# A change to a kernel

A Trainium2 kernel in raw Bass. Each change is traced through the code before it is run; then its result is given, and at the end why.

## The inputs

The reference program's inputs, by name, type and shape:

~~~text
L0_attn_hidden_states: float32 [8, 256, 128]
L0_attn_in_proj_w: float32 [512, 128]
L0_attn_conv_w: float32 [256, 32, 4]
L0_attn_conv_b: float32 [256]
L0_attn_ln_g: float32 [256]
L0_attn_ln_b: float32 [256]
L0_attn_fc_w: float32 [128, 256]
L0_attn_fc_b: float32 [128]
L0_attn_cproj_w: float32 [256, 128]
L0_attn_cproj_b: float32 [256]
L0_attn_out_w: float32 [128, 256]
L0_ffn_gate_w: float32 [8, 128]
L0_ffn_w1: float32 [8, 128, 352]
L0_ffn_w2: float32 [8, 352, 128]
L0_ffn_w3: float32 [8, 128, 352]
L1_attn_Wqkv: float32 [128, 384]
L1_attn_bqkv: float32 [384]
L1_attn_Wout: float32 [128, 128]
L1_attn_bout: float32 [128]
L1_attn_omega: float32 [8, 32]
L1_ffn_w1_w: float32 [512, 128]
L1_ffn_w1_s: float32 [512]
L1_ffn_w2_w: float32 [512, 128]
L1_ffn_w2_s: float32 [512]
L1_ffn_h1_w: float32 [512, 512]
L1_ffn_h1_s: float32 [512]
L1_ffn_h2_w: float32 [512, 512]
L1_ffn_h2_s: float32 [512]
L1_ffn_w3_w: float32 [128, 512]
L1_ffn_w3_s: float32 [128]
~~~

## The kernel

This version passes the check below. Parts that the changes do not touch are left out, as marked.

~~~python
import numpy as np
import concourse.bass as bass
from concourse import mybir
from contextlib import ExitStack
P = 128
BATCHES, SEQ, D = 8, 256, 128
TOKENS = BATCHES * SEQ
TILES = SEQ // P
INNER, TAPS, GROUPS = 256, 4, 8
PAD = TAPS - 1
EXPERTS, TOP_K, HIDDEN = 8, 2, 352
HIDDEN_TILES = -(-HIDDEN // P)
SLOT_TILES = TOKENS * TOP_K // P + EXPERTS - 1
# ... lines 14 to 28 left out
REGION = TOKENS + P
ROWS = EXPERTS * REGION + DUMMY_TILES * P
HEADS, FEATS = 16, 32
HEAD_DIM = D // HEADS
GROUP_HEADS = P // FEATS
HEAD_GROUPS = HEADS // GROUP_HEADS
FF = 512
FF_TILES = FF // P
ATTENTION_STEPS, MLP_LAG = 12, 3
EARLY = 2
FLY = 3
# ... lines 40 to 48 left out
C_IDENT, C_BEFORE, C_KVMASK = 0, P, 2 * P
# ... lines 50 to 66 left out
def attention(step, first=0, end=ATTENTION_STEPS):
    for s in range(first, end):
        step(s)
def alone(engine, carrier):
    engine.sem_inc(carrier, 1)
def live(n, count):
    return not isinstance(n, int) or 0 <= n < count
def wait(engine, semaphore, value):
    if not isinstance(value, int) or value > 0:
        engine.wait_ge(semaphore, value)
def build(nc, A, out):
    fp32, f32r, bf16 = mybir.dt.float32, mybir.dt.float32r, mybir.dt.bfloat16
    u32, i32 = mybir.dt.uint32, mybir.dt.int32
    ALU, ACT, AX = mybir.AluOpType, mybir.ActivationFunctionType, mybir.AxisListType
    ctx = ExitStack()
    with ctx:
        def sb(name, shape, dt=fp32):
            return ctx.enter_context(nc.sbuf_tensor("sb_" + name, shape, dt))
        def sems(prefix, names):
            return {n: ctx.enter_context(nc.semaphore(f"{prefix}_{n}")) for n in names.split()}
# ... lines 87 to 89 left out
        ident = const[:, C_IDENT:C_IDENT + P]
# ... lines 91 to 102 left out
        w2 = sb("w2", [P, EXPERTS, HIDDEN_TILES, D])
        qk_w = sb("qk_w", [P, 2, P])
# ... lines 105 to 111 stand in the diff
        ff_s = sb("ff_s", [P, 4, FF_TILES])
        ff_out_s = sb("ff_out_s", [P, D])
# ... lines 114 to 117 left out
        before = sb("before", [P, P], bf16)
        ones_bf = sb("ones_bf", [P, P], bf16)
        ones = sb("ones", [P, FEATS])
# ... lines 121 to 129 left out
        mid_out = sb("mid_out", [P, D])
        w13_hi = sb("w13_hi", [P, EXPERTS, 2 * HIDDEN], f32r)
# ... lines 132 to 138 stand in the diff
        xT_hi, xT_lo = sb("xT_hi", [P, 2, PAD + SEQ], f32r), sb("xT_lo", [P, 2, PAD + SEQ], f32r)
        touched = sb("touched", [P, 1])
# ... lines 141 to 147 left out
        res = sb("res", [P, TILES * D])
        x1T = sb("x1T", [P, SEQ])
        stats = sb("stats", [P, TILES, 6])
        mv = sb("mv", [P, TILES, 2])
        veps = sb("veps", [P, TILES])
        rstd = sb("rstd", [P, TILES])
# ... lines 154 to 157 left out
        stats_h = sb("stats_h", [P, TILES, 6])
        mv_h = sb("mv_h", [P, TILES, 2])
        veps_h = sb("veps_h", [P, TILES])
        rstd_hs = sb("rstd_hs", [P, 2, TILES])
        rstd_h = rstd_hs[:, 0, :]
# ... lines 163 to 201 left out
        hid_room, hidT_room, act1_room, rows_in, f_res, ff_out = (stage[:, a:b] for a, b in zip(starts, starts[1:]))
# ... lines 203 to 208 left out
        hid, hidT = (r.rearrange("p (j f) -> p j f", j=FLY) for r in (hid_room, hidT_room))
# ... lines 210 to 213 left out
        x_kept = rows_by_k[:, :, :, 0, 0:D]
        kv_turned = hT[:, 0, 0, :]
        kvT = hT[:, 0, 1, 0:P].rearrange("p (g c) -> p g c", c=FEATS)
        sum1 = work[:, 0, 0:SEQ].rearrange("p (t d) -> p t d", d=D)
        res2_of = (res, work[:, 0, SEQ:])
        v_rooms = room(xT_in)[:, :, SEQ:].rearrange("p (n t) (g c) -> p n t g c", t=TILES, c=2 * FEATS)
        own_column = v_rooms[:, 0, 0, :, FEATS:]
        x2T = work[:, 1, SEQ:]
# ... lines 222 to 228 stand in the diff
        x3T_hi, x3T_lo = (over(w, 0, BATCHES, SEQ) for w in (w13_hi, w13_lo))
        a_hi, a_lo = (over(w, TOKENS, FF_TILES, SEQ) for w in (w13_hi, w13_lo))
# ... lines 231 to 237 stand in the diff
        f_last = room(xT_in)[:, :, 0:SEQ]
        f_out = work[:, 2, 0:TILES * D]
        odd = sb("odd", [P, 2 * FF_TILES + 1])
        odd_any = sb("odd_any", [P, 2 * FF_TILES + 1])
        odd_i = sb("odd_i", [FEATS, 1], i32)
# ... lines 243 to 250 stand in the diff
            return ps[:, bank + m % 2, m // 2 * SEQ:(m // 2 + 1) * SEQ]
        def second_bank(b, m):
            return ps[:, 4 + (m + 2) % 4, 0:SEQ] if isinstance(b, int) and b == 0 else half_bank(4, m)
        ld = sems("ld", "const bias front x_first x conv w13_a w13_b w2 att ff ff_h0 ff_h1")
        wt = sems("wt", "before memset hid_zero conv_mm front_hi front_lo fc_g conv_b3 cproj_bb small_mm small out_b3 zero_rows moe_hi moe_lo att_hi att_lo ff_hi ff_lo fi_hi fi_lo ff_out odd_any odd_mm odd_i")
        g0 = sems("g0", "x_hi x_lo front gate h mv rstd pre tr pre_tr hT fc mid out res"
# ... lines 257 to 259 left out
        carrier = sems("carrier", "dve pool")
        tb = sems("tb", "ends step ready rest")
        mo = sems("mo", "tr hi lo up act1 hid hid_tr hidT down out stored_ahead")
# ... lines 263 to 269 stand in the diff
        block = ctx.enter_context(nc.Block())
        def loaded(engine, table, first, count, most):
            return nc.values_load_multi_w_load_instructions(table[0:1, bass.ds(first, count)], engines=(engine,),
                                                            min_val=0, max_val=most, skip_runtime_bounds_check_because="the table is built within these bounds")[1]
        @block.sync
        def _(sp):
# ... lines 276 to 282 left out
            for half, sem in enumerate((ld["w13_a"], ld["w13_b"])):
                part = slice(half * EXPERTS // 2, (half + 1) * EXPERTS // 2)
                sp.dma_start(w13[:, part, :], A["w13"][:, part, :]).then_inc(sem, 16)
# ... lines 286 to 289 left out
            for tile, src in ((qk_b, "qk_b"), (wv, "wv"), (bv, "bv"), (wout, "wout"), (bout, "bout")):
# ... lines 291 to 304 left out
            def pads(first, count):
                end = loaded(mybir.EngineType.SP, ends, first, count, EXPERTS * REGION)
# ... lines 307 to 354 left out
        def _(pool):
# ... lines 356 to 393 left out
            def route_step(i):
# ... lines 395 to 398 left out
                if i == 6:
                    pool.wait_ge(wt["moe_lo"], EXPERTS)
                    pool.memset(hid[:, :, :], 0.0).then_inc(wt["hid_zero"], 1)
# ... lines 402 to 410 left out
            def split_qk(i):
                if i == 0:
                    pool.wait_ge(ld["att"], 16 * 7)
                    nc.gpsimd.tensor_copy(qk_hi[:, :, :], qk_w[:, :, :]).then_inc(wt["att_hi"], 1)
# ... lines 415 to 426 stand in the diff
                    nc.gpsimd.tensor_copy(fi_hi, ff_in).then_inc(wt["fi_hi"], 1)
                else:
                    pool.wait_ge(wt["fi_hi"], 1)
                    nc.gpsimd.tensor_tensor(fi_lo, ff_in, fi_hi.bitcast(fp32), ALU.subtract).then_inc(wt["fi_lo"], 1)
# ... lines 431 to 433 left out
            def split_bout(n):
                less = [const[:, C_SPLIT + k:C_SPLIT + k + 1] for k in range(3)]
                part, rest = b_part[:, 0:D], b_rest[:, 0:D]
# ... lines 437 to 439 left out
                elif n in (1, 4):
                    nc.gpsimd.tensor_scalar(part, bout3[:, :], less[n // 4], None, ALU.mult).then_inc(at["bout3"], 1)
                elif n in (2, 5):
                    nc.gpsimd.tensor_tensor(rest, bout[:, :] if n == 2 else rest, part, ALU.subtract).then_inc(at["bout3"], 1)
# ... lines 444 to 446 left out
                    nc.gpsimd.tensor_scalar(bout3[:, :], rest, less[2], None, ALU.mult).then_inc(at["bout3"], 1)
            def prepare(n):
# ... lines 449 to 455 stand in the diff
                    scaled_out()
                elif n < 14:
                    split_bout(n - 7)
            def store_answers(t):
                pool.wait_ge(mo["out"], t + 1 + max(0, 4 - t // 2))
                wait(pool, mo_out[t % FLY], 16 * ((t - AHEAD) // FLY))
                alone(pool, carrier["pool"])
                nc.gpsimd.indirect_dma_start(
                    answers[:, :], bass.IndirectOffsetOnAxis(ap=routed_row(t)[:, AT_DEST:AT_DEST + 1].bitcast(u32), axis=0),
                    routed_row(t)[:, 0:D], None).then_inc(mo["stored_ahead"] if t < AHEAD else mo_out[t % FLY], 16)
            def answers_sum(b):
                if live(b, BATCHES):
# ... lines 468 to 484 stand in the diff
            def x3_root(b):
                if live(b, BATCHES):
# ... lines 487 to 497 stand in the diff
                b = i - 3
                if live(b, BATCHES):
                    inverse_root(ff["mv"], ff["rstd"], b + 1, mv, veps, rstd, TILES)
                if live(i, BATCHES):
                    for m in range(FF_TILES // 2 if isinstance(i, int) and i in (1, BATCHES - 1) else FF_TILES):
                        pool.wait_ge(ff["a_hi"], FF_TILES * i + m + 1)
                        nc.gpsimd.tensor_tensor(a_lo[:, m, :], f_a[:, m, :], a_hi[:, m, :].bitcast(fp32), ALU.subtract).then_inc(ff["a_lo"], 1)
            for t in range(31):
                store_answers(t)
                if t >= AHEAD - 1:
                    prepare(t - AHEAD + 1)
# ... lines 509 to 516 stand in the diff
                x2_root(1)
# ... lines 518 to 523 stand in the diff
                for c in range(GROUP_HEADS):
# ... lines 525 to 541 stand in the diff
            mlp_rest(1)
            steps(pool, BATCHES, MLP_LAG, mlp_rest, ahead=1, first=EARLY)
        @block.scalar
        def _(act):
            act.dma_start(w_gate[:, :], A["w_gate"]).then_inc(ld["front"], 16)
            act.dma_start(const[:, :], A["const"]).then_inc(ld["const"], 16)
            act.dma_start(conv_b[:, :], A["conv_b"]).then_inc(ld["bias"], 16)
# ... lines 549 to 552 left out
            nc.scalar.activation(front_hi[:, TAPS, :], w_gate[:, :], ACT.Copy).then_inc(wt["front_hi"], 1)
            for t in range(2):
                act.wait_ge(wt["conv_mm"], t + 1)
                nc.scalar.activation(front_hi[:, 0:TAPS, t * P:(t + 1) * P],
                                     ps[:, t, :].rearrange("p (k o) -> p k o", o=P), ACT.Copy).then_inc(wt["front_hi"], 1)
            def high_part(b):
# ... lines 559 to 561 left out
                nc.scalar.activation(xT_hi[:, b % 2, :], xT_in[:, b, :], ACT.Copy).then_inc(g0["x_hi"], 1)
# ... lines 563 to 643 left out
            def expert_step(t):
# ... lines 645 to 647 left out
                if t in SPLIT_AT:
                    r = SPLIT_AT.index(t)
                    act.wait_ge(ld["ff_h0"] if r < FF_TILES else ld["ff_h1"], 16)
                    nc.scalar.activation(fh_hi[:, r, :], ff_h[r // FF_TILES][:, r % FF_TILES, :], ACT.Copy).then_inc(wt["ff_hi"], 1)
            for t in range(6, 39):
                expert_step(t)
# ... lines 654 to 699 stand in the diff
                    act.wait_ge(wt["ff_lo"], 2 * FF_TILES)
                    act.wait_ge(at["res"], BATCHES)
                    act.wait_ge(at["x2"], BATCHES)
                    act.wait_ge(at["lo"], BATCHES)
                    act.wait_ge(at["v_tok"], BATCHES)
# ... lines 705 to 740 left out
            biased_and_squared(0, 1)
            key_exps(0)
# ... lines 743 to 751 stand in the diff
            mlp_first(1, (2,))
# ... lines 753 to 767 left out
        def _(dve):
            V = nc.vector
            def by_tile(rows):
                return rows.rearrange("p (t d) -> p t d", d=D)
            def split(hi, lo, src, sem_hi, sem_lo, n):
# ... lines 773 to 785 left out
            def moments(src, stats_, mv_, tiles, width, sem, n):
                row_sums(src, stats_, tiles, width, sem)
                row_moments(stats_, mv_, tiles, sem, n)
            def normalise(dst, src, mv_, rstd_, tiles, width, sem):
                for t in range(tiles):
                    cols = slice(t * width, (t + 1) * width)
# ... lines 792 to 794 left out
            def normalise_rows(b, src, mv_, rstd_, sem):
                for t in range(TILES):
                    last = V.scalar_tensor_tensor(x_kept[:, b, t, :], src[:, t * D:(t + 1) * D], mv_[:, t, 0:1],
                                                  rstd_[:, t:t + 1].to_broadcast([P, D]), ALU.subtract, ALU.mult)
                last.then_inc(sem, 1)
            V.memset(earlier[:, :, :], 0.0).then_inc(wt["before"], 1)
            dve.wait_ge(ld["const"], 16)
            V.tensor_copy(before[:, :], const[:, C_BEFORE:C_BEFORE + P]).then_inc(wt["before"], 1)
# ... lines 803 to 811 left out
            V.tensor_copy(first_rows[:, :], const[:, C_ROW:C_ROW + max(PHASE_TILES)]).then_inc(wt["before"], 1)
# ... lines 813 to 983 left out
            def place(b):
# ... lines 985 to 1034 left out
            def scaled_product(b):
# ... lines 1036 to 1038 left out
                for t in range(TILES):
                    cols = slice(t * D, (t + 1) * D)
# ... lines 1041 to 1047 left out
                V.tensor_tensor(res_of[b % 2][:, 0:SEQ], ps[:, 7, 0:SEQ], x_in[:, b, :], ALU.add).then_inc(g0["res"], 1)
# ... lines 1049 to 1156 left out
            def expert_step(t):
# ... lines 1158 to 1160 left out
                if t - 1 in SPLIT_AT:
                    r = SPLIT_AT.index(t - 1)
                    dve.wait_ge(wt["ff_hi"], r + 1)
                    V.tensor_tensor(fh_lo[:, r, :], ff_h[r // FF_TILES][:, r % FF_TILES, :], fh_hi[:, r, :].bitcast(fp32),
                                    ALU.subtract).then_inc(wt["ff_lo"], 1)
# ... lines 1166 to 1174 left out
            def odd_weights():
                dve.wait_ge(wt["odd_any"], 2 * FF_TILES + 1)
                V.tensor_scalar(odd_any[:, :], odd[:, :], 0.0, None, ALU.not_equal).then_inc(wt["odd_any"], 1)
# ... lines 1178 to 1196 stand in the diff
                    moments(res2_of[b % 2], stats_of[b % 2], mv_of[b % 2], TILES, D, at["mv"], b + 1)
            def x2_norm(b):
                if live(b, BATCHES):
                    dve.wait_ge(at["rstd"], 2 * b + 2)
                    normalise_rows(b, res2_of[b % 2], mv_of[b % 2], rstd_of[b % 2], at["x2"])
            def biased_v(b):
                if live(b, BATCHES):
                    if b == 0:
                        dve.wait_ge(at["ones"], 2)
                    dve.wait_ge(at["v_mm"], b + 1)
                    wait(dve, at["kv_mm"], b - 1)
                    by_group = "p (t g c) -> p t g c"
                    for t in range(TILES):
                        last = V.tensor_tensor(v_rooms[:, b % 2, t, :, 0:FEATS],
                                               ps[:, 2, t * D:(t + 1) * D].rearrange("p (g c) -> p g c", c=FEATS),
                                               bv[:, :].rearrange("p (g c) -> p g c", c=FEATS), ALU.add)
                    last.then_inc(at["v_tok"], 1)
            def own_sums(b):
# ... lines 1215 to 1221 stand in the diff
                                    own.unsqueeze(2).to_broadcast([P, HEAD_GROUPS, GROUP_HEADS, HEAD_DIM]),
                                    const[:, C_KVMASK:C_KVMASK + FEATS].rearrange("p (h d) -> p h d", d=HEAD_DIM).unsqueeze(1).to_broadcast(
                                        [P, HEAD_GROUPS, GROUP_HEADS, HEAD_DIM]), ALU.mult).then_inc(at["kv"], 1)
# ... lines 1225 to 1234 left out
            def x3_residual(b):
                if live(b, BATCHES):
# ... lines 1237 to 1271 stand in the diff
                        n = FF_TILES * i + m
                        dve.wait_ge(ff["silu"], n + 1)
                        wait(dve, ff["a_lo"], FF_TILES * i if isinstance(i, int) and i == 2 else n - FF_TILES + 1)
                        V.scalar_tensor_tensor(f_a[:, m, :], ps[:, first_bank(i, m), SEQ:], ff_s[:, 1, m:m + 1],
                                               f_silu[:, m, :], ALU.mult, ALU.mult).then_inc(ff["act"], 1)
            def shared_low_parts(b):
                for m in range(FF_TILES // 2, FF_TILES):
                    dve.wait_ge(ff["a_hi"], FF_TILES * b + m + 1)
                    V.tensor_tensor(a_lo[:, m, :], f_a[:, m, :], a_hi[:, m, :].bitcast(fp32), ALU.subtract).then_inc(ff["a_lo"], 1)
            def mlp_rest(i):
                b = i - 3
                if live(b, BATCHES):
# ... lines 1284 to 1286 left out
                    V.tensor_tensor(by_tile(f_res), out_rows, x_kept[:, b, :, :], ALU.add).then_inc(ff["res"], 1)
                    dve.wait_ge(ff["res"], b + 1)
                    moments(f_res, stats, mv, TILES, D, ff["mv"], b + 1)
                    dve.wait_ge(ff["rstd"], 2 * b + 2)
# ... lines 1291 to 1296 left out
            def low_parts_of_second(b, tiles=range(FF_TILES)):
                for m in tiles:
                    if live(b, BATCHES):
# ... lines 1300 to 1303 left out
                        hi, lo = g_rooms(b)
# ... lines 1305 to 1315 left out
                        V.tensor_copy(a_hi[:, m, :], f_a[:, m, :]).then_inc(ff["a_hi"], 1)
            def mlp_step(i):
# ... lines 1318 to 1348 stand in the diff
            mlp_first(0, (0, 1))
            x3_residual(7)
            mlp_first(0, (2, 3))
            parts_of_first(0)
# ... lines 1353 to 1369 left out
        def _(pe):
            mm, transpose = nc.tensor.matmul, nc.tensor.transpose
            def mm3(dst, lhs, rhs, start, stop):
                mm(dst, lhs[0], rhs[0], start=start, stop=False)
                mm(dst, lhs[0], rhs[1], start=False, stop=False)
                return mm(dst, lhs[1], rhs[0], start=False, stop=stop)
# ... lines 1376 to 1397 left out
            def front(b, t, part):
# ... lines 1399 to 1403 left out
                def x_at(tap):
                    cols = slice(t * P + tap, t * P + tap + P)
# ... lines 1406 to 1419 left out
            def transposes(b):
                pe.wait_ge(g0["h"], b + 1)
                wait(pe, g0["hT"], b)
                for t in range(TILES):
                    for k in range(2):
                        cols = slice((2 * t + k) * P, (2 * t + k + 1) * P)
# ... lines 1426 to 1514 left out
            def up_products(u):
                if live(u, SLOT_TILES):
# ... lines 1517 to 1525 left out
                    for w in range(2):
                        cols = slice(w * HIDDEN, (w + 1) * HIDDEN)
# ... lines 1528 to 1579 left out
                down_product(t - 4)
            for t in range(6, 39):
                expert_step(t)
            def odd_weights():
                pe.wait_ge(wt["odd_any"], 2 * FF_TILES + 2)
                pe.wait_ge(mo["lo"], SLOT_TILES)
                mm(ps[0:FEATS, 0, 0:2 * FF_TILES + 1], ones[:, :], odd_any[:, :], start=True, stop=True).then_inc(wt["odd_mm"], 1)
            def x2_transposes(b):
# ... lines 1588 to 1604 stand in the diff
                        last = mm(ps[:, 2, t * D:(t + 1) * D], x2T[:, t * P:(t + 1) * P], wv[:, :], start=True, stop=True)
                    last.then_inc(at["v_mm"], 1)
            def keys_or_queries(b, part):
                if live(b, BATCHES):
# ... lines 1609 to 1650 stand in the diff
                if live(b, BATCHES):
                    if b == 0:
                        pe.wait_ge(at["tiny3"], 1)
                    pe.wait_ge(at["kv"], b + 1)
                    pe.wait_ge(at["qp"], b + 1)
                    wait(pe, at["res3"], b)
# ... lines 1657 to 1665 left out
            def attention_rows(b):
                if live(b, BATCHES):
# ... lines 1668 to 1670 left out
                    for t in range(TILES):
                        dst = ps[:, 3, t * D:(t + 1) * D]
                        mm(dst, ones_bf[:, :], bout3[:, :], start=True, stop=False)
                        last = mm(dst, att[:, t * P:(t + 1) * P], wout[:, :], start=False, stop=True)
                    last.then_inc(at["out"], 1)
            def x3_transposes(b):
# ... lines 1677 to 1696 stand in the diff
                mm(dst, w_hi, x_hi, start=start, stop=False)
                last = mm(dst, w_hi, x_lo, start=False, stop=stop and exact)
                return last if exact else mm(dst, w_lo, x_hi, start=False, stop=stop)
            def first_layer(i, tiles, exact):
                pe.wait_ge(at["x3_lo"], i + 1)
                for m in tiles:
                    n = FF_TILES * i + m
                    if not isinstance(i, int) or i > 0:
                        wait(pe, ff["act"], (1 if isinstance(i, int) and i == 1 else n, n - 3, n - 3, n - 2)[m])
                    for w in range(2):
                        rows = slice(m * P, (m + 1) * P)
# ... lines 1708 to 1710 left out
            def square_layer(layer, b, tiles, x_hi, x_lo, ready, read, done, exact):
# ... lines 1712 to 1714 left out
                for m in tiles:
                    rows = slice(m * P, (m + 1) * P)
# ... lines 1717 to 1724 left out
            def square_layer_by_rows(layer, tiles, x_hi, x_lo, ready, done, exact):
                for k in range(FF_TILES):
                    pe.wait_ge(ready, k + 1)
                    for m in tiles:
                        rows = slice(m * P, (m + 1) * P)
# ... lines 1730 to 1786 left out
            x2_transposes(1)
            values(0)
            expert_step(42)
# ... lines 1790 to 1800 stand in the diff
            query_products(0)
            attention(attention_step, first=4, end=ATTENTION_STEPS - 1)
            def mlp(exact):
# ... lines 1804 to 1808 left out
                pe.wait_ge(at["res3"], BATCHES)
# ... lines 1810 to 1836 left out
def layouts(a):
    f = np.float32
    tiled = lambda w: np.ascontiguousarray(w.reshape(-1, P, w.shape[-1]).transpose(1, 0, 2))
    cols = lambda v: np.ascontiguousarray(v.reshape(-1, P).T)
    rows = lambda v: np.ascontiguousarray(np.broadcast_to(v[None, :], (P, v.shape[0])))
    A = {}
# ... lines 1843 to 1863 left out
    A["gate_wT"] = np.ascontiguousarray(a["L0_ffn_gate_w"].T)
    A["w13"] = np.ascontiguousarray(np.concatenate([a["L0_ffn_w1"], a["L0_ffn_w3"]], 2).transpose(1, 0, 2))
    w2 = np.zeros((EXPERTS, HIDDEN_TILES * P, D), f)
# ... lines 1867 to 1883 stand in the diff
    A["ff_h"] = np.ascontiguousarray(np.concatenate([tiled(np.ascontiguousarray(a[n].T)) for n in ("L1_ffn_h1_w", "L1_ffn_h2_w")], 1))
    A["ff_s"] = np.ascontiguousarray(np.stack([cols(a[f"L1_ffn_{n}_s"]) for n in ("w1", "w2", "h1", "h2")], 1))
# ... lines 1886 to 1898 left out
    for n in range(3):
        part = (left.view(np.uint32) & np.uint32(0xffff0000)).view(f)
# ... lines 1901 to 1915 left out
    arrays, A = {}, {}
    for name, a in laid.items():
        arrays[f"in_{name}"] = a
        A[name] = nc.dram_tensor(f"in_{name}", a.shape, mybir.dt.from_np(a.dtype), kind="ExternalInput").ap()
# ... lines 1920 to 1923 left out
~~~

## The check

Each version is built for the chip and then run in the instruction-level simulator with its race detector on. The run must end, and the outputs must be finite and agree with the reference within bounds. A version can fail by a data race, a semaphore race, a deadlock, NaN or inf, wrong values, a read of memory that it has not written, or a refusal by the build. The simulator fills memory that was never written with NaN and refuses most reads of bytes that still belong to an earlier tile. The race detector takes semaphore waits and drains, with what follows from them, as order. Queue order serves between TensorE's matmuls and transposes, except in the row-tile case below; on another engine it does not order a compute instruction's write after an earlier compute instruction's read, whatever the distance. It also counts as data races, when nothing orders them, two engines on one PSUM bank and 32-partition quadrant, reads included; two matmuls from different row tiles of one tiling mode into one bank and quadrant; and two Pool instructions in which different Q7 cores both read or both write the same 16 partitions, the cores being counted from each operand's start partition. A wait on an engine's compute instruction covers its earlier compute instructions. Most reads of SBUF or PSUM bytes last written under another tensor's name are refused, padding included.

## Change 1, to the kernel above

~~~diff
--- before.py
+++ after.py
@@ -105,7 +105,7 @@
         qk_b = sb("qk_b", [P, 2])
         wv = sb("wv", [P, D])
         bv = sb("bv", [P, D])
-        omega = sb("omega", [P, 2, 2 * P])
+        omega = sb("omega", [P, 4, P])[:, 0:2, :]
         wout = sb("wout", [P, D])
         bout = sb("bout", [P, D])
         ff_in = conv_bd[:, :, :]
@@ -132,7 +132,7 @@
         w13_lo = sb("w13_lo", [P, EXPERTS, 2 * HIDDEN], f32r)
         sb("gap_before_qk", [P, 16])
         qk_hi, qk_lo = sb("qk_hi", [P, 2, P], f32r), sb("qk_lo", [P, 2, P], f32r)
-        om_hi, om_lo = sb("om_hi", [P, 2, 2 * P], f32r), sb("om_lo", [P, 2, 2 * P], f32r)
+        sb("gap_after_qk", [P, 8 * P])
         fh_hi, fh_lo = sb("fh_hi", [P, 2 * FF_TILES, FF], f32r), sb("fh_lo", [P, 2 * FF_TILES, FF], f32r)
         sb("gap_after_fh", [P, 16])
         ff_out_w = sb("ff_out_w", [P, FF_TILES, D])
@@ -222,7 +222,7 @@
         rden, att = work[:, 2, SEQ:], work[:, 3, 0:SEQ]
         x2_hi, x2_lo = ([w[:, n, 0:SEQ] for n in range(2)] for w in (xT_hi, xT_lo))
         st = room(x_in)[:, :, 0:SEQ]
-        kp = hidT_room[:, 0:TILES * HEADS * FEATS].rearrange("p (t f) -> p t f", t=TILES)
+        kp = hidT_room[:, 0:TILES * HEADS * FEATS].rearrange("p (g t f) -> p g t f", g=HEAD_GROUPS, t=TILES)
         qp = act1_room[:, 0:HEAD_GROUPS * SEQ].rearrange("p (g t) -> p g t", t=SEQ)
         def over(parts, first, n, k):
             return parts[:, :, :].rearrange("p e c -> p (e c)")[:, first:first + n * k].rearrange("p (n k) -> p n k", k=k)
@@ -231,7 +231,6 @@
         g_hi, g_lo = (over(w, TOKENS + FF_TILES * SEQ, FF_TILES, SEQ) for w in (w13_hi, w13_lo))
         def g_rooms(b):
             return (x3T_hi[:, 0:FF_TILES, :], x3T_lo[:, 0:FF_TILES, :]) if isinstance(b, int) and b == BATCHES - 1 else (g_hi, g_lo)
-        st_hi, st_lo = (over(w, TOKENS + 2 * FF_TILES * SEQ, 4, SEQ) for w in (w13_hi, w13_lo))
         fi_hi, fi_lo = (over(w, 0, 2, FF) for w in (front_hi, front_lo))
         f_silu = work[:, 0:2, :].rearrange("p n (m t) -> p (n m) t", t=SEQ)
         f_a, f_g = room(x_in)[:, :, 0:SEQ], room(x_in)[:, :, SEQ:]
@@ -243,8 +242,9 @@
         ps = ctx.enter_context(nc.psum_tensor("ps", [P, 8, 512], fp32))
         in_bank, opening_bank = (1, 2, 3, 1), (1, 2, 6, 7)
         front_ps = (ps[:, 0:2, :], ps[:, 2:4, :])
-        def x3_rows(b):
-            return ps[:, 0, 0:SEQ] if b < BATCHES - 1 else f_res
+        features = ps[:, 4:4 + HEAD_GROUPS, SEQ:]
+        def qk_ps(b, part):
+            return ps[:, 7 if isinstance(b, int) and b == 0 and part == 0 else 1, (1 - part) * SEQ:(2 - part) * SEQ]
         def first_bank(i, m):
             return opening_bank[m] if isinstance(i, int) and i == 0 else in_bank[m]
         def half_bank(bank, m):
@@ -263,7 +263,7 @@
         mo_out = [ctx.enter_context(nc.semaphore(f"mo_stored{j}")) for j in range(FLY)]
         mo_in = [ctx.enter_context(nc.semaphore(f"mo_loaded{j}")) for j in range(FLY)]
         at_got = [ctx.enter_context(nc.semaphore(f"at_got{b}")) for b in range(BATCHES)]
-        at = sems("at", "ones sum1 res mv rstd x2 tr x2T lo qk st st_hi st_lo v_mm v_tok"
+        at = sems("at", "ones sum1 res mv rstd x2 tr x2T lo qk st v_mm v_tok"
                   " kf kp qf qp kv_mm kv_turned kv nd rden att out bout3 tiny3"
                   " res3 mv3 rstd3 x3 tr3 x3_hi x3_lo")
         ff = sems("ff", "in_mm silu act a_hi a_lo g1 g_hi g_lo g2 h1_mm h2_mm out_mm res mv rstd out stored")
@@ -415,12 +415,6 @@
                 else:
                     pool.wait_ge(wt["att_hi"], 1)
                     nc.gpsimd.tensor_tensor(qk_lo[:, :, :], qk_w[:, :, :], qk_hi[:, :, :].bitcast(fp32), ALU.subtract).then_inc(wt["att_lo"], 1)
-            def split_omega(i):
-                if i == 0:
-                    nc.gpsimd.tensor_copy(om_hi[:, :, :], omega[:, :, :]).then_inc(wt["att_hi"], 1)
-                else:
-                    pool.wait_ge(wt["att_hi"], 2)
-                    nc.gpsimd.tensor_tensor(om_lo[:, :, :], omega[:, :, :], om_hi[:, :, :].bitcast(fp32), ALU.subtract).then_inc(wt["att_lo"], 1)
             def split_ff_in(i):
                 if i == 0:
                     pool.wait_ge(ld["ff"], 16 * 4)
@@ -449,7 +443,7 @@
                 if n < 2:
                     split_qk(n)
                 elif n < 4:
-                    split_omega(n - 2)
+                    return
                 elif n < 6:
                     split_ff_in(n % 2)
                 elif n == 6:
@@ -468,17 +462,17 @@
                     pool.wait_ge(at_got[b], 16)
                     wait(pool, at["res"], b)
                     nc.gpsimd.tensor_tensor(sum1[:, :, :], got(b)[:, :, 0, :], got(b)[:, :, 1, :], ALU.add).then_inc(at["sum1"], 1)
+            def x2_residual(b):
+                if live(b, BATCHES):
+                    pool.wait_ge(at["sum1"], b + 1)
+                    wait(pool, at["x2"], b - 1)
+                    nc.gpsimd.tensor_tensor(res2_of[b % 2][:, :].rearrange("p (t d) -> p t d", d=D), sum1[:, :, :],
+                                            x_kept[:, b, :, :], ALU.add).then_inc(at["res"], 1)
             def low_x2(b):
                 if live(b, BATCHES):
                     pool.wait_ge(at["x2T"], b + 1)
                     wait(pool, at["qk"], 2 * b - 2)
                     nc.gpsimd.tensor_tensor(x2_lo[b % 2], x2T, x2_hi[b % 2].bitcast(fp32), ALU.subtract).then_inc(at["lo"], 1)
-            def low_parts(b, part):
-                if live(b, BATCHES):
-                    n, used = (slice(0, 2), at["qf"]) if part else (slice(2, 4), at["kf"])
-                    pool.wait_ge(at["st_hi"], 2 * b + part + 1)
-                    wait(pool, used, b)
-                    nc.gpsimd.tensor_tensor(st_lo[:, n, :], st[:, n, :], st_hi[:, n, :].bitcast(fp32), ALU.subtract).then_inc(at["st_lo"], 1)
             def x2_root(b):
                 if live(b, BATCHES):
                     inverse_root(at["mv"], at["rstd"], b + 1, mv_of[b % 2], veps, rstd_of[b % 2], TILES)
@@ -487,11 +481,10 @@
                     inverse_root(at["mv3"], at["rstd3"], b + 1, mv_h, veps_h, rstd_h, TILES)
             def attention_step(s):
                 answers_sum(s)
-                low_parts(s - 4, 1)
                 x3_root(s - 6)
                 x2_root(s - 1)
-                low_parts(s - 3, 0)
                 low_x2(s - 2)
+                x2_residual(s)
             def mlp_first(i):
                 pass
             def mlp_rest(i):
@@ -509,8 +502,10 @@
             def attention_first():
                 store_answers(31)
                 answers_sum(0)
+                x2_residual(0)
                 store_answers(32)
                 answers_sum(1)
+                x2_residual(1)
                 x2_root(0)
                 store_answers(33)
                 store_answers(34)
@@ -518,6 +513,7 @@
                 low_x2(0)
                 store_answers(35)
                 answers_sum(2)
+                x2_residual(2)
                 pool.wait_ge(wt["ff_lo"], 2 * FF_TILES)
                 pool.memset(own_column, 0.0).then_inc(at["ones"], 1)
                 pool.wait_ge(at["ones"], 1)
@@ -525,17 +521,16 @@
                     last = pool.memset(own_column[:, c, c * HEAD_DIM:(c + 1) * HEAD_DIM], 1.0)
                 last.then_inc(at["ones"], 1)
                 store_answers(36)
-                low_parts(0, 0)
                 store_answers(37)
                 low_x2(1)
                 store_answers(38)
-                low_parts(0, 1)
                 x2_root(2)
                 answers_sum(3)
-                low_parts(1, 0)
+                x2_residual(3)
                 low_x2(2)
                 x2_root(3)
                 answers_sum(4)
+                x2_residual(4)
             attention_first()
             attention(attention_step, first=5, end=ATTENTION_STEPS + 1)
             x3_root(7)
@@ -654,46 +649,41 @@
             def biased_and_squared(b, part):
                 if live(b, BATCHES):
                     act.wait_ge(at["qk"], 2 * b + part + 1)
-                    wait(act, at["st_lo"], 2 * b - 1 + part)
-                    w, n = (0, 0) if part else (1, 2)
-                    product = ps[:, 7, (1 - part) * SEQ:(2 - part) * SEQ]
+                    wait(act, at["qf"] if part else at["kf"], b)
+                    w = 1 - part
                     if b == 0:
                         act.wait_ge(wt["ff_lo"], FF_TILES)
-                    low, high = slice(0, 64), slice(64, 128)
-                    nc.scalar.activation(st[low, n, :], product[low, :], ACT.Identity, bias=qk_b[low, w:w + 1])
-                    nc.scalar.activation(st[high, n + 1, :], product[high, :], ACT.Identity, bias=qk_b[high, w:w + 1])
-                    nc.scalar.activation(st[high, n, :], product[low, :], ACT.Square, bias=qk_b[low, w:w + 1])
-                    nc.scalar.activation(st[low, n + 1, :], product[high, :], ACT.Square, bias=qk_b[high, w:w + 1]).then_inc(at["st"], 1)
+                    nc.scalar.activation(st[:, 2 * part, :], qk_ps(b, part), ACT.Identity, bias=qk_b[:, w:w + 1])
+                    nc.scalar.activation(st[:, 2 * part + 1, :], qk_ps(b, part), ACT.Square, bias=qk_b[:, w:w + 1]).then_inc(at["st"], 1)
             def key_exps(b):
                 if live(b, BATCHES):
                     act.wait_ge(at["kf"], b + 1)
                     wait(act, at["kv_mm"], b)
-                    nc.scalar.activation(kp[:, :, :], ps[:, 4:6, :], ACT.Exp).then_inc(at["kp"], 1)
+                    nc.scalar.activation(kp[:, :, :, :].rearrange("p g t f -> p g (t f)"), features, ACT.Exp).then_inc(at["kp"], 1)
             def query_exps(b):
                 if live(b, BATCHES):
                     act.wait_ge(at["qf"], b + 1)
                     wait(act, at["nd"], b)
-                    nc.scalar.activation(qp[:, :, :].rearrange("p g t -> p (g t)"),
-                                         ps[:, 4:6, :].rearrange("p a t -> p (a t)"), ACT.Exp).then_inc(at["qp"], 1)
+                    nc.scalar.activation(qp[:, :, :], features, ACT.Exp).then_inc(at["qp"], 1)
             def turned_x2(b):
                 if live(b, BATCHES):
                     act.wait_ge(at["tr"], b + 1)
                     wait(act, at["qk"], 2 * b - 2)
-                    nc.scalar.activation(x2_hi[b % 2], ps[:, 6, 0:SEQ], ACT.Copy)
+                    nc.scalar.activation(x2_hi[b % 2], ps[:, 0, 0:SEQ], ACT.Copy)
                     wait(act, at["v_mm"], b)
                     wait(act, at["lo"], b)
-                    nc.scalar.activation(x2T, ps[:, 6, 0:SEQ], ACT.Copy).then_inc(at["x2T"], 1)
+                    nc.scalar.activation(x2T, ps[:, 0, 0:SEQ], ACT.Copy).then_inc(at["x2T"], 1)
             def high_x3(b):
                 if live(b, BATCHES):
                     act.wait_ge(at["tr3"], b + 1)
                     nc.scalar.activation(x3T_hi[:, b, :], ps[:, 0, SEQ:], ACT.Copy).then_inc(at["x3_hi"], 1)
             def attention_step(s):
-                biased_and_squared(s - 4, 1)
-                high_x3(s - 7)
-                key_exps(s - 4)
-                biased_and_squared(s - 3, 0)
-                turned_x2(s - 2)
-                query_exps(s - 4)
+                query_exps(s - 3)
+                turned_x2(s - 1)
+                biased_and_squared(s - 2, 1)
+                key_exps(s - 2)
+                high_x3(s - 5)
+                biased_and_squared(s - 1, 0)
             def mlp_first(i, tiles=range(FF_TILES)):
                 if isinstance(i, int) and i == 0:
                     act.wait_ge(ld["ff"], 16 * 4)
@@ -743,9 +733,11 @@
             biased_and_squared(1, 0)
             query_exps(0)
             turned_x2(2)
-            attention(attention_step, first=5)
+            biased_and_squared(1, 1)
+            key_exps(1)
+            biased_and_squared(2, 0)
+            attention(attention_step, first=4, end=ATTENTION_STEPS - 1)
             nc.scalar.activation(touched[:, :], ones[:, 0:1], ACT.Silu)
-            high_x3(5)
             mlp_first(0)
             mlp_first(1, (0, 1))
             high_x3(6)
@@ -1178,19 +1170,6 @@
             def odd_count():
                 dve.wait_ge(wt["odd_mm"], 1)
                 V.tensor_reduce(odd_i[:, :], ps[0:FEATS, 0, 0:2 * FF_TILES + 1], axis=AX.X, op=ALU.max).then_inc(wt["odd_i"], 1)
-            def high_parts(b, part):
-                if live(b, BATCHES):
-                    dve.wait_ge(at["st"], 2 * b + part + 1)
-                    wait(dve, at["qf"] if part else at["kf"], b)
-                    if b == 0:
-                        dve.wait_ge(mo["up"], SLOT_TILES)
-                    n = slice(0, 2) if part else slice(2, 4)
-                    V.tensor_copy(st_hi[:, n, :], st[:, n, :]).then_inc(at["st_hi"], 1)
-            def x2_residual(b):
-                if live(b, BATCHES):
-                    dve.wait_ge(at["sum1"], b + 1)
-                    wait(dve, at["x2"], b - 1)
-                    V.tensor_tensor(by_tile(res2_of[b % 2][:, :]), sum1[:, :, :], x_kept[:, b, :, :], ALU.add).then_inc(at["res"], 1)
             def x2_moments(b):
                 if live(b, BATCHES):
                     dve.wait_ge(at["res"], b + 1)
@@ -1215,7 +1194,7 @@
                 if live(b, BATCHES):
                     dve.wait_ge(at["kv_mm"], b + 1)
                     wait(dve, at["nd"], b)
-                    V.transpose(kv_turned, ps[:, 1, 0:2 * P]).then_inc(at["kv_turned"], 1)
+                    V.transpose(kv_turned, ps[:, 2, SEQ:]).then_inc(at["kv_turned"], 1)
                     dve.wait_ge(at["kv_turned"], b + 1)
                     own = kv_turned[:, 0:HEAD_GROUPS * (FEATS + HEAD_DIM)].rearrange("p (g c) -> p g c", c=FEATS + HEAD_DIM)[:, :, 0:HEAD_DIM]
                     V.tensor_tensor(kvT.rearrange("p g (h d) -> p g h d", d=HEAD_DIM),
@@ -1237,35 +1216,32 @@
                     dve.wait_ge(at["out"], b + 1)
                     dve.wait_ge(at["x2"], b + 1)
                     wait(dve, at["x3"], b)
-                    if b < BATCHES - 1:
-                        wait(dve, at["x3_hi"], b)
-                    V.tensor_tensor(by_tile(x3_rows(b)), by_tile(ps[:, 3, 0:SEQ]), x_kept[:, b, :, :], ALU.add).then_inc(at["res3"], 1)
+                    V.tensor_tensor(by_tile(f_res), by_tile(ps[:, 3, 0:SEQ]), x_kept[:, b, :, :], ALU.add).then_inc(at["res3"], 1)
             def x3_moments(b):
                 if live(b, BATCHES):
                     dve.wait_ge(at["res3"], b + 1)
-                    moments(x3_rows(b), stats_h, mv_h, TILES, D, at["mv3"], b + 1)
+                    moments(f_res, stats_h, mv_h, TILES, D, at["mv3"], b + 1)
             def x3_norm(b):
                 if live(b, BATCHES):
                     dve.wait_ge(at["rstd3"], 2 * b + 2)
-                    normalise_rows(b, x3_rows(b), mv_h, rstd_h, at["x3"])
+                    normalise_rows(b, f_res, mv_h, rstd_h, at["x3"])
             def low_x3(b):
                 if live(b, BATCHES):
                     dve.wait_ge(at["x3_hi"], b + 1)
                     V.tensor_tensor(x3T_lo[:, b, :], ps[:, 0, SEQ:], x3T_hi[:, b, :].bitcast(fp32), ALU.subtract).then_inc(at["x3_lo"], 1)
             def attention_step(s):
-                x3_residual(s - 6)
-                high_parts(s - 4, 1)
-                x3_moments(s - 6)
-                low_x3(s - 7)
-                x2_residual(s)
+                biased_v(s - 3)
                 inverse_sums(s - 5)
-                high_parts(s - 3, 0)
                 attended(s - 5)
+                own_sums(s - 4)
                 x3_norm(s - 6)
+                if s < ATTENTION_STEPS:
+                    x3_residual(s - 5)
                 x2_moments(s)
                 x2_norm(s - 1)
-                biased_v(s - 3)
-                own_sums(s - 4)
+                if s < ATTENTION_STEPS:
+                    low_x3(s - 6)
+                    x3_moments(s - 5)
             def mlp_first(i, tiles=range(FF_TILES)):
                 for m in tiles:
                     if live(i, BATCHES):
@@ -1318,31 +1294,23 @@
                 mlp_first(i)
                 mlp_rest(i)
             expert_step(36)
-            x2_residual(0)
             expert_step(37)
             x2_moments(0)
             expert_step(38)
-            x2_residual(1)
             x2_norm(0)
             expert_step(39)
             x2_moments(1)
             expert_step(40)
             x2_norm(1)
             expert_step(41)
-            x2_residual(2)
-            high_parts(0, 0)
             x2_moments(2)
             odd_weights()
             biased_v(0)
-            high_parts(0, 1)
             x2_norm(2)
-            high_parts(1, 0)
-            x2_residual(3)
             x2_moments(3)
             own_sums(0)
             x2_norm(3)
             biased_v(1)
-            x2_residual(4)
             x2_moments(4)
             odd_count()
             attention(attention_step, first=5, end=ATTENTION_STEPS + 1)
@@ -1588,17 +1556,19 @@
                 if live(b, BATCHES):
                     pe.wait_ge(at["x2"], b + 1)
                     wait(pe, at["x2T"], b)
+                    wait(pe, at["x3_lo"], b - 4)
                     if b == 0:
                         pe.wait_ge(g0["x1T"], BATCHES)
                         pe.wait_ge(g0["row"], BATCHES)
                         pe.wait_ge(tb["ready"], PHASES)
                     for t in range(TILES):
-                        last = transpose(ps[:, 6, t * P:(t + 1) * P], x_kept[:, b, t, :], ident)
+                        last = transpose(ps[:, 0, t * P:(t + 1) * P], x_kept[:, b, t, :], ident)
                     last.then_inc(at["tr"], 1)
             def values(b):
                 if live(b, BATCHES):
                     pe.wait_ge(at["x2T"], b + 1)
                     wait(pe, at["v_tok"], b)
+                    wait(pe, at["kv_turned"], b - 1)
                     if b == 0:
                         pe.wait_ge(mo["act1"], SLOT_TILES)
                     for t in range(TILES):
@@ -1609,42 +1579,42 @@
                     pe.wait_ge(at["lo"], b + 1)
                     wait(pe, at["st"], 2 * b + part)
                     if b == 0:
-                        pe.wait_ge(wt["att_lo"], 2)
+                        pe.wait_ge(wt["att_lo"], 1)
                     w = 1 - part
-                    mm3(ps[:, 7, w * SEQ:(w + 1) * SEQ], (qk_hi[:, w, :], qk_lo[:, w, :]),
+                    mm3(qk_ps(b, part), (qk_hi[:, w, :], qk_lo[:, w, :]),
                         (x2_hi[b % 2], x2_lo[b % 2]), True, True).then_inc(at["qk"], 1)
+            group_rows = [slice(g * FEATS, (g + 1) * FEATS) for g in range(HEAD_GROUPS)]
             def key_features(b):
                 if live(b, BATCHES):
-                    pe.wait_ge(at["st_lo"], 2 * b + 1)
+                    pe.wait_ge(at["st"], 2 * b + 1)
                     wait(pe, at["qp"], b)
                     if b == 0:
                         pe.wait_ge(mo["out"], SLOT_TILES)
                     for t in range(TILES):
                         cols = slice(t * P, (t + 1) * P)
                         for n in range(2):
-                            last = mm3(ps[:, 4 + t, n * 256:(n + 1) * 256], (st_hi[:, 2 + n, cols], st_lo[:, 2 + n, cols]),
-                                       (om_hi[:, n, :], om_lo[:, n, :]), True, True)
+                            for g, rows in enumerate(group_rows):
+                                last = mm(features[:, g, cols], st[rows, n, cols], omega[rows, n, :], start=n == 0, stop=n == 1)
                     last.then_inc(at["kf"], 1)
             def query_features(b):
                 if live(b, BATCHES):
-                    pe.wait_ge(at["st_lo"], 2 * b + 2)
+                    pe.wait_ge(at["st"], 2 * b + 2)
                     pe.wait_ge(at["kp"], b + 1)
-                    for g in range(HEAD_GROUPS):
-                        n, cols = g // 2, slice((g % 2) * P, (g % 2 + 1) * P)
-                        last = mm3(ps[:, 4 + g // 2, (g % 2) * SEQ:(g % 2 + 1) * SEQ], (om_hi[:, n, cols], om_lo[:, n, cols]),
-                                   (st_hi[:, n, :], st_lo[:, n, :]), True, True)
+                    for n in range(2):
+                        for g, rows in enumerate(group_rows):
+                            last = mm(features[:, g, :], omega[rows, n, :], st[rows, 2 + n, :], start=n == 0, stop=n == 1)
                     last.then_inc(at["qf"], 1)
             def key_sums(b):
                 if live(b, BATCHES):
                     pe.wait_ge(at["kp"], b + 1)
-                    pe.wait_ge(at["v_tok"], b + 1)
+                    pe.wait_ge(at["v_tok"], min(b + 2, BATCHES))
                     wait(pe, at["kv"], b)
                     for part in range(2):
                         for t in range(TILES):
-                            by_place = kp[:, t, :].rearrange("p (g h f) -> p h g f", h=GROUP_HEADS, f=FEATS)
+                            by_place = kp[:, :, t, :].rearrange("p g (h f) -> p h g f", f=FEATS)
                             for c in range(GROUP_HEADS):
                                 kept = own_column[:, c, :] if part else v_rooms[:, b % 2, t, c, 0:FEATS]
-                                last = mm(ps[32 * c:32 * c + 32, 1, part * P:(part + 1) * P], kept, by_place[:, c, :, :],
+                                last = mm(ps[32 * c:32 * c + 32, 2, SEQ + part * P:SEQ + (part + 1) * P], kept, by_place[:, c, :, :],
                                           start=t == 0, stop=t == TILES - 1)
                     last.then_inc(at["kv_mm"], 1)
             def query_products(b):
@@ -1677,20 +1647,21 @@
                 if live(b, BATCHES):
                     pe.wait_ge(at["x3"], b + 1)
                     wait(pe, at["x3_lo"], b)
+                    pe.wait_ge(at["x2T"], min(b + 5, BATCHES))
                     if b == 0:
                         pe.wait_ge(wt["odd_i"], 1)
                     for t in range(TILES):
                         last = transpose(ps[:, 0, SEQ + t * P:SEQ + (t + 1) * P], x_kept[:, b, t, :], ident)
                     last.then_inc(at["tr3"], 1)
             def attention_step(s):
-                x2_transposes(s - 1)
                 values(s - 2)
                 query_features(s - 3)
+                x2_transposes(s - 1)
                 keys_or_queries(s - 2, 1)
                 key_sums(s - 3)
+                key_features(s - 2)
                 attention_rows(s - 4)
                 x3_transposes(s - 5)
-                key_features(s - 2)
                 keys_or_queries(s - 1, 0)
                 query_products(s - 3)
             def mlp_product(dst, w_hi, w_lo, x_hi, x_lo, start, stop, exact):
@@ -1790,11 +1761,11 @@
             keys_or_queries(0, 1)
             key_features(0)
             keys_or_queries(1, 0)
+            values(1)
             query_features(0)
             x2_transposes(2)
-            values(1)
+            keys_or_queries(1, 1)
             key_sums(0)
-            keys_or_queries(1, 1)
             odd_weights()
             key_features(1)
             keys_or_queries(2, 0)
@@ -1867,17 +1838,17 @@
     w2[:, :HIDDEN] = a["L0_ffn_w2"]
     A["w2"] = np.ascontiguousarray(w2.reshape(EXPERTS, HIDDEN_TILES, P, D).transpose(2, 0, 1, 3))
     wq, bq = a["L1_attn_Wqkv"], a["L1_attn_bqkv"]
-    half = D // 2
     A["qk_w"] = np.ascontiguousarray(np.stack([wq[:, 0:D], wq[:, D:2 * D]], 1))
     A["qk_b"] = np.ascontiguousarray(np.stack([bq[0:D], bq[D:2 * D]], 1))
     by_place = np.arange(D).reshape(HEAD_GROUPS, GROUP_HEADS, HEAD_DIM).transpose(1, 0, 2).reshape(-1)
     A["wv"] = np.ascontiguousarray(wq[:, 2 * D:][:, by_place])
     A["bv"] = rows(bq[2 * D:][by_place])
-    om = np.zeros((P, 2 * P), f)
-    for n in range(HEADS // 2):
-        om[n * HEAD_DIM:(n + 1) * HEAD_DIM, n * FEATS:(n + 1) * FEATS] = a["L1_attn_omega"]
-        om[half + n * HEAD_DIM:half + (n + 1) * HEAD_DIM, n * FEATS:(n + 1) * FEATS] = -0.5
-    A["omega"] = np.ascontiguousarray(np.stack([om, np.concatenate([om[half:], om[:half]], 0)], 1))
+    om = np.zeros((P, 2, P), f)
+    for n in range(HEADS):
+        rows_of_head, place = slice(n * HEAD_DIM, (n + 1) * HEAD_DIM), n % GROUP_HEADS
+        om[rows_of_head, 0, place * FEATS:(place + 1) * FEATS] = a["L1_attn_omega"]
+        om[rows_of_head, 1, place * FEATS:(place + 1) * FEATS] = -0.5
+    A["omega"] = om
     A["wout"] = np.ascontiguousarray(a["L1_attn_Wout"])
     A["bout"] = rows(a["L1_attn_bout"])
     A["ff_in"] = np.ascontiguousarray(np.stack([a["L1_ffn_w1_w"].T, a["L1_ffn_w2_w"].T], 1))
~~~

### Trace

1. Hunks in order.
- `omega` becomes `[P, 4, P][:, 0:2, :]`. `om_hi`/`om_lo` become the filler `gap_after_qk`, `[P, 8*P]`.
- `kp` is viewed as `p g t f`. `st_hi`/`st_lo` go.
- `x3_rows` goes. `features = ps[:, 4:8, SEQ:]` and `qk_ps` (bank 7 upper half for b=0 part 0, otherwise bank 1) are new.
- Semaphores `st_hi` and `st_lo` go.
- Pool: `split_omega` and `low_parts` go, and `x2_residual` moves in from DVE.
- ACT: `biased_and_squared` writes full 128 rows, the exps read `features`, `turned_x2` reads bank 0, and the steps are reordered.
- DVE: `high_parts` and `x2_residual` go, `kv` is read from `ps[:, 2, SEQ:]`, x3 rows live in `f_res`, and step order and opening change.
- PE: `x2_transposes` goes to bank 0, feature products use 32-row tiles, `key_sums` goes to bank 2 with a new `v_tok` value, and waits and opening order change.
- Layouts: `omega` and its bias rows are rebuilt.

2. Sizes. `omega` keeps 4*128 fp32 = 2048 bytes per partition. `om_hi` and `om_lo` were 2*512*4 = 4096 bytes, and the filler is 1024*4 = 4096. No address moves. Both host and on-chip `omega` are [P, 2, P], so the load covers all that is read. `att_lo` is now incremented once, and PE waits for 1. That closes.

3. Do row tiles share a bank? `features[:, g, cols]` is bank 4+g, and `rows` g are partitions 32g to 32g+31. Row tile 0 goes to bank 4, tile 3 to bank 7, so no bank sees two row tiles. In `key_features`, t=0 n=0 starts, n=1 adds, then t=1 n=0 starts on other columns. The Trainium skill's PSUM page says `first_mm` clears bits and not data, so the finished t=0 columns survive. The values are also right: group g holds heads 4g to 4g+3, `place = n % GROUP_HEADS` puts each head in its own 32 columns, and n=1 adds -0.5 times the sum of squares. That closes.

4. Does bank 7 clash for b=0? `qk_ps(0, 0)` is `ps[:, 7, 256:512]`, the same place as `features[:, 3]`. `key_features(0)` waits for `st` >= 1, whose increment follows both ACT reads of it. That closes.

5. Pool `x2_residual(b)` reads `sum1` after waiting for `sum1` >= b+1. The next `answers_sum`, for b+1, waits for `res` >= b+1. The reuse of `res2_of[b % 2]` waits for `x2` >= b-1. The operands are SBUF, legal for Pool. In the opening, `x2_residual(2)` needs `x2` >= 1, from DVE `x2_norm(0)`. That needs `x2_root(0)`, which stands earlier on Pool. `x2_residual(3)` needs `x2` >= 2, from `x2_norm(1)`, served by `x2_root(1)` earlier on Pool. These close.

6. The changed wait in `key_sums`: `pe.wait_ge(at["v_tok"], min(b + 2, BATCHES))`. For b=0 it asks for 2, for b=3 it asks for 5, for b=7 it asks for 8. Who supplies these? `biased_v(b)` ends with `last.then_inc(at["v_tok"], 1)`, one per batch, so the value 2 needs `biased_v(1)`.

7. Steady state first. DVE `attention_step(s)` now opens with `biased_v(s - 3)` and later calls `own_sums(s - 4)`. At s=5 that is `biased_v(2)`, then `own_sums(1)`. `own_sums(1)` waits for `kv_mm` >= 2, from `key_sums(1)`, which needs `v_tok` >= 3, already given by `biased_v(2)`. At s=8: `biased_v(5)`, then `own_sums(4)`, whose `key_sums(4)` needs 6, supplied. At s=11: `own_sums(7)` needs `key_sums(7)`, which asks for 8, supplied by `biased_v(7)` at s=10. The order suits the steady part.

8. The opening on DVE is written out by hand. After the hunk it reads: `biased_v(0)`, `x2_norm(2)`, `x2_moments(3)`, `own_sums(0)`, `x2_norm(3)`, `biased_v(1)`, `x2_moments(4)`, `odd_count()`. Can `own_sums(0)` pass before `biased_v(1)`? Its first line is `dve.wait_ge(at["kv_mm"], b + 1)`, here 1. `kv_mm` is incremented by `last.then_inc(at["kv_mm"], 1)` at the end of `key_sums`. The first such call on PE is `key_sums(0)`, after `keys_or_queries(1, 1)`. It holds at `v_tok` >= 2, and `v_tok` stands at 1 after `biased_v(0)`.

9. Is there another way out? The DVE queue runs in program order: the Trainium skill's TensorE page says ACT and DVE are strict FIFO, so `biased_v(1)` cannot overtake the blocked wait. `biased_v(1)` is after `own_sums(0)` in every schedule, and no other printed line increments `v_tok` or `kv_mm`. Before the change, the wait in `key_sums(0)` was `b + 1` = 1, which `biased_v(0)` met. So DVE waits for `kv_mm` = 1, PE waits for `v_tok` = 2, and each supply stands behind the other's wait. This is a closed cycle.

10. Does PE reach `key_sums(0)`? `values(1)` needs `x2T` >= 2 and `v_tok` >= 1. `query_features(0)` needs `st` >= 2 and `kp` >= 1. `x2_transposes(2)` needs `x2` >= 3, from `x2_norm(2)`, which stands before `own_sums(0)` on DVE. Its `rstd` >= 6 comes from `x2_root(2)` on Pool, behind `low_x2(1)` and the stores, none of which needs `own_sums`. If PE stopped earlier, the run would hang all the same, since DVE would still never pass.

11. A remaining place: `odd_weights` on PE writes `ps[0:FEATS, 0, 0:9]` after `x2_transposes(2)` has put rows in `ps[:, 0, 0:SEQ]`. ACT `turned_x2(2)` reads those, and no printed wait in `odd_weights` asks for `x2T` >= 3. Could this show first? `odd_weights` stands after `key_sums(0)` on PE, and PE never gets past that wait. It is masked.

12. Another: `x2_transposes(0)` now uses bank 0 during the expert steps. `odd_weights` waits for `mo["lo"]` for that bank, while `x2_transposes(0)` has only `x2` >= 1, which covers DVE work up to `x2_norm(0)`, after `expert_step(38)`. Whether the last low part is in that step is decided in left-out lines, so no verdict rests on it.

13. Weighing. The cycle in steps 8 and 9 holds on every schedule and is reached in the opening of attention. The bank 0 overwrite of step 11 lies behind it, and step 12 is only possible. The forecast is a run that never ends, with PE at `v_tok` >= 2 and DVE at `kv_mm` >= 1.

Verdict before the run: it deadlocks (chance of passing: 3 in 100).

### Result

The version deadlocked.

~~~text
DeadlockException: Deadlock detected!
simulate(): machine quiescent with 48 timeline(s) still parked — deadlock:
  core 0 I-1065: parked on SemWait { wait: SyncWait { sync_type: semaphore, id: 207, ant_name: Some("at_mv"), wait_mode: sem_ge_imm, wait_value: Some(10), wait_reg: None }, receive_overhead_ns: 8 }
  core 0 I-1788: parked on SemWait { wait: SyncWait { sync_type: semaphore, id: 217, ant_name: Some("at_kf"), wait_mode: sem_ge_imm, wait_value: Some(2), wait_reg: None }, receive_overhead_ns: 4 }
  core 0 I-3239: parked on SemWait { wait: SyncWait { sync_type: semaphore, id: 221, ant_name: Some("at_kv_mm"), wait_mode: sem_ge_imm, wait_value: Some(1), wait_reg: None }, receive_overhead_ns: 7 }
  core 0 I-501: parked on SemWait { wait: SyncWait { sync_type: semaphore, id: 252, ant_name: Some("ff_out"), wait_mode: sem_ge_imm, wait_value: Some(1), wait_reg: None }, receive_overhead_ns: 0 }
[cut]
~~~

## Trying a fix

Steps 8 and 9 found it: I-3239 is `own_sums(0)` at `at_kv_mm` 1, while `key_sums(0)` needs `v_tok` 2; its line is cut. `biased_v(1)` must precede `own_sums(0)`. Step 11's bank 0 overwrite needs `x2T` 3, and `x2_transposes(3)` needs `odd_i` 1.

~~~diff
--- before.py
+++ after.py
@@ -1309,7 +1309,7 @@
             x2_norm(2)
             x2_moments(3)
+            biased_v(1)
             own_sums(0)
             x2_norm(3)
-            biased_v(1)
             x2_moments(4)
             odd_count()
@@ -1552,4 +1552,5 @@
                 pe.wait_ge(wt["odd_any"], 2 * FF_TILES + 2)
                 pe.wait_ge(mo["lo"], SLOT_TILES)
+                pe.wait_ge(at["x2T"], 3)
                 mm(ps[0:FEATS, 0, 0:2 * FF_TILES + 1], ones[:, :], odd_any[:, :], start=True, stop=True).then_inc(wt["odd_mm"], 1)
             def x2_transposes(b):
@@ -1558,4 +1559,6 @@
                     wait(pe, at["x2T"], b)
                     wait(pe, at["x3_lo"], b - 4)
+                    if b == 3:
+                        pe.wait_ge(wt["odd_i"], 1)
                     if b == 0:
                         pe.wait_ge(g0["x1T"], BATCHES)
~~~

`values(1)` stands before `key_sums(0)` on PE, so `biased_v(1)` can run and lift `v_tok` to 2. `turned_x2(2)` needs nothing behind `odd_weights`, and `odd_count` needs nothing behind `x2_transposes(3)`, so the two new waits close no cycle. The `v_tok` wait keeps DVE off bank 2 during `key_sums`. The main risk is an early bank 0 or bank 7 use against left-out expert code, or a later fault the hang hid. Chance of passing: 73 in 100.

The patched version passed the check.

The run confirms that the opening no longer deadlocks and that the three hunks together pass; the patched version was not run on a chip. The moved `biased_v(1)` cures the hang. No run tested the two waits alone. They give up an overlap: PE can stand at `odd_weights` for `turned_x2(2)`, and at `x2_transposes(3)` for `odd_count`. The `odd_i` wait in `x3_transposes(0)` is redundant with or without them: its wait for `x3` >= 1 is met by DVE `x3_norm(0)`, which stands after `odd_count`.

## Why change 1 failed

The deciding rule is that an engine's queue cannot pass a blocked wait; the Trainium skill's TensorE page calls DVE strict FIFO. By it a chip would hang too (not run). The kernel before the change had the same order of `own_sums(0)` and `biased_v(1)`, but its `key_sums` asked for `b + 1`, which `biased_v(0)` alone met.

The trace in hindsight. The forecast was right. Steps 6, 8 and 9 decided it. The parked `at_kf` at 2 supports step 10, since likely `key_exps(1)` follows `biased_and_squared(1, 1)` and so PE had finished `keys_or_queries(1, 1)`.

Step 12 is false where it says `x2_transposes(0)` "has only `x2` >= 1": for b=0 it also waits for `g0["x1T"]`, `g0["row"]` and `tb["ready"]`. Its doubt rests on left-out lines. The patched version leaves those waits as they were, and its run reported no fault there.

Step 11's overwrite was never reached in the failing version, and no run had it without its mend. By the printed lines no wait in `odd_weights` itself ordered it after `turned_x2(2)`. The patched version supplies that order with `x2T` >= 3, and holds `x2_transposes(3)` until `odd_count` has read the same bank.

To carry over. When a change raises a wait from this batch's count to the next batch's, check the hand-written opening as well as the steady loop: the supplier of the higher count must stand before any wait, on its own queue, that depends on the waiting instruction.
